# A change to a kernel

A Trainium2 kernel in Tile for eight cores. Each change is traced through the code before it is run; then its result is given, and at the end why.

## The inputs

From the reference program:

~~~python
kernel_name = 'mk_seq_preln_d1_jaxref_r4_4f9719'
~~~

The reference program's inputs, by name, type and shape, before any split over the cores:

~~~text
L0_attn_x: bfloat16 [8, 512, 256]
L0_attn_Wq: bfloat16 [256, 256]
L0_attn_bq: bfloat16 [256]
L0_attn_Wk: bfloat16 [256, 256]
L0_attn_bk: bfloat16 [256]
L0_attn_Wv: bfloat16 [256, 256]
L0_attn_bv: bfloat16 [256]
L0_attn_Wo: bfloat16 [256, 256]
L0_attn_bo: bfloat16 [256]
L0_ffn_gate_w: bfloat16 [16, 256]
L0_ffn_Wg: bfloat16 [16, 1024, 256]
L0_ffn_Wu: bfloat16 [16, 1024, 256]
L0_ffn_Wd: bfloat16 [16, 256, 1024]
L0_ffn_Sg: bfloat16 [512, 256]
L0_ffn_Su: bfloat16 [512, 256]
L0_ffn_Sd: bfloat16 [256, 512]
~~~

## The kernel

This version passes the check below.

~~~python
import numpy as np
import ml_dtypes
from concourse import mybir
import concourse.bass as bass
from concourse.libnrt import PhysicalAddress, get_dma_mask_from_physical, logical_to_physical_core_id
AF = mybir.ActivationFunctionType
ALU = mybir.AluOpType
AX = mybir.AxisListType
BF = mybir.dt.bfloat16
F32 = mybir.dt.float32
I32 = mybir.dt.int32
ALL = ("core_a", "core_b", "hbm")
RG = [list(range(8))]
NEG = -1.0e30
ROW = 144
T_SEARCH = 16
PASSES = 4
def input_shard_spec():
    return {
        "L0_attn_x": (ALL, None, None),
        "L0_ffn_Wg": (ALL, None, None),
        "L0_ffn_Wu": (ALL, None, None),
        "L0_ffn_Wd": (ALL, None, None),
    }
def _const_tables():
    p = np.arange(128)[:, None]
    cols, off = {"A": [], "B": [], "C": []}, {}
    def put(tb, name, a):
        off[name] = (tb, sum(c.shape[1] for c in cols[tb]), a.shape[1])
        cols[tb].append(a.astype(np.float32))
    put("A", "ident", (p == np.arange(128)[None]).astype(np.float32))
    put("A", "bm", (p // 16 == np.arange(8)[None]).astype(np.float32))
    put("A", "bm4", ((p % 64) // 16 == np.arange(4)[None]).astype(np.float32))
    put("A", "e0", np.repeat((p == 0), 16, 1).astype(np.float32))
    put("A", "ones", np.ones((128, 128)))
    c = np.arange(130)[None]
    r = p % 64
    band = np.where(c < 65, (c == 0) | (c - 1 >= r), (c == 65) | (c - 66 <= r))
    for name in ("mid", "0", "3"):
        hs = []
        for half in range(2):
            ok = band
            if name == "0":
                ok = ok & ~((c == 0) & ((half == 0) | (r == 0)))
                if half == 0:
                    ok = ok & ~((c > 0) & (c < 65))
            if name == "3" and half == 1:
                ok = ok & ~(c > 65)
            hs.append(np.where(ok, 0, NEG))
        put("B", "ms_" + name, np.concatenate(hs, 1))
    vb = np.zeros((128, 272))
    for i in range(16):
        vb[i, i * 17:(i + 1) * 17] = 1
    put("B", "vbm", vb)
    q = np.arange(128)[None]
    put("C", "tri", (p < q).astype(np.float32) - 1 - 1023 * (p == q))
    put("C", "pcol", p.astype(np.float32))
    put("C", "iv", np.repeat(np.arange(32), 32)[None].repeat(128, 0))
    put("C", "iu", np.repeat(32 * np.arange(16), 32)[None].repeat(128, 0))
    put("C", "jj", 128 * np.arange(32)[None].repeat(128, 0))
    return {k: np.concatenate(v, 1).astype(ml_dtypes.bfloat16) for k, v in cols.items()}, off
def kernel(tc, ins, outs):
    nc = tc.nc
    V, S, G, PE = nc.vector, nc.scalar, nc.gpsimd, nc.tensor
    ET = mybir.EngineType
    x_in = ins["L0_attn_x"]
    out = outs[0]
    tabs, off = _const_tables()
    ctab = {k: nc.inline_tensor(v, name="ctab" + k) for k, v in tabs.items()}
    fio = np.zeros((128, 2 * T_SEARCH), np.float32)
    fio[:] = np.tile(np.arange(T_SEARCH), 2)[None]
    ftab = nc.inline_tensor(fio, name="ftab")
    em = np.zeros((8, 128, 2, 16), np.float32)
    for c in range(8):
        for e in range(2):
            em[c, :, e, 2 * c + e] = 1.0
    etab = nc.inline_tensor(em.reshape(8, 128, 32), name="etab")
    pid = nc.gpsimd.partition_id()
    from contextlib import ExitStack
    with ExitStack() as st:
        sb = st.enter_context(tc.tile_pool(name="sb", bufs=1))
        wk = st.enter_context(tc.tile_pool(name="wk", bufs=2))
        ps = st.enter_context(tc.tile_pool(name="ps", bufs=1, space=bass.MemoryType.PSUM))
        dr = st.enter_context(tc.tile_pool(name="dr", bufs=1, space=bass.MemoryType.DRAM))
        def T(shape, dt, name):
            return sb.tile(shape, dt, name=name)
        def psS(dt=F32):
            return ps.tile([128, 512 if dt == F32 else 1024], dt, name="psS", tag="S", bufs=5)
        def psX(dt=F32):
            return ps.tile([128, 512 if dt == F32 else 1024], dt, name="psX", tag="mx", bufs=2)
        def psO(dt=F32):
            return ps.tile([128, 512 if dt == F32 else 1024], dt, name="psO", tag="O", bufs=1)
        def psM(dt=F32):
            flip[0] ^= 1
            return psX(dt) if flip[0] else psO(dt)
        flip = [0]
        S.preload_act_table_set("natural_log_exp_and_others")
        xt = T([128, 4, 256], BF, "xt")
        W = {n: T([128, 2, 256], BF, n) for n in ("Wq", "Wk", "Wv", "Wo")}
        cts = {k: T([128, v.shape[1]], BF, "ct" + k) for k, v in tabs.items()}
        bqc = T([128, 2], BF, "bqc")
        brow = T([1, 2, 256], BF, "brow")
        boc = T([128, 2], BF, "boc")
        bob = T([128, 256], BF, "bob")
        gw = T([16, 256], BF, "gw")
        ft = T([128, 2 * T_SEARCH], F32, "ft")
        emask = T([128, 2, 16], F32, "emask")
        def ldw(eng, n):
            eng.dma_start(out=W[n][:], in_=ins["L0_attn_" + n].rearrange("(k p) d -> p k d", p=128))
        nc.sync.dma_start(out=xt[:], in_=x_in[0].rearrange("(t p) d -> p t d", p=128))
        S.dma_start(out=cts["A"][:], in_=ctab["A"][:])
        ldw(nc.sync, "Wk")
        ldw(S, "Wq")
        nc.sync.dma_start(out=bqc[:], in_=ins["L0_attn_bq"][:].rearrange("(g p) -> p g", p=128))
        ldw(nc.sync, "Wv")
        S.dma_start(out=cts["B"][:], in_=ctab["B"][:])
        for i, n in enumerate(("bv", "bo")):
            nc.sync.dma_start(out=brow[:, i, :], in_=ins["L0_attn_" + n][:].unsqueeze(0))
        def C(name, rows=128):
            tb, o, n = off[name]
            return cts[tb][0:rows, o:o + n]
        ident, ones = C("ident"), C("ones")
        iof = ft[:, 0:2 * T_SEARCH]
        SgT = T([128, 2, 512], BF, "SgT")
        SuT = T([128, 2, 512], BF, "SuT")
        SdT = T([128, 4, 256], BF, "SdT")
        WgT = [T([128, 2, 1024], BF, f"WgT{e}") for e in range(2)]
        WuT = [T([128, 2, 1024], BF, f"WuT{e}") for e in range(2)]
        WdT = [T([128, 8, 256], BF, f"WdT{e}") for e in range(2)]
        ctr = [dr.tile([8, 4, 128, 256], BF, name=f"ctr{e}") for e in range(2)]
        ctr_flat = [c[:].rearrange("r t p d -> (r t p d)").rearrange("(a p f) -> a p f", p=128, f=2048) for c in ctr]
        zz = T([128, 2048], BF, "zz")
        late = [(SgT, ins["L0_ffn_Sg"][:]), (SuT, ins["L0_ffn_Su"][:]), (SdT, ins["L0_ffn_Sd"][:])]
        for e in range(2):
            late += [(WgT[e], ins["L0_ffn_Wg"][e]), (WuT[e], ins["L0_ffn_Wu"][e]), (WdT[e], ins["L0_ffn_Wd"][e])]
        def late_dma(n):
            for _ in range(n):
                if late:
                    a, b = late.pop(0)
                    nc.sync.dma_start_transpose(out=a[:], in_=b)
        def late_zero(a, eng=nc.sync):
            eng.dma_start(out=ctr_flat[a // 4][a % 4], in_=zz[:])
        KT = T([128, 2, 512], BF, "KT")
        KM = T([128, 2, 4, 640], BF, "KM")
        eps = T([128, 1], F32, "eps")
        Q016 = T([128, 48], BF, "Q016")
        Va = T([128, 4, 272], BF, "Va")
        Vs = T([128, 5, 272], BF, "Vs")
        VR = T([128, 2, 4, 16, 17], BF, "VR")
        cb = T([128, 6], F32, "cb")
        V.memset(eps[:], 1e-5)
        G.tensor_copy(cb[:, 2:6], C("bm4"))
        G.tensor_scalar(cb[:, 0:2], bqc[:], 0.25, None, op0=ALU.mult)
        G.memset(KM[:, :, :, 0:64], 0.0); G.memset(KM[:, :, :, 576:640], 0.0)
        G.memset(Q016[:], 0.0)
        G.memset(VR[:], 0.0)
        G.memset(zz[:], 0.0)
        G.memset(Va[:].rearrange("p t (h d) -> p t h d", d=17)[:, :, :, 16:17], 1.0)
        G.memset(Vs[0:64, 0, :], 0.0); G.memset(Vs[64:128, 4, :], 0.0)
        ldw(G, "Wo")
        G.dma_start(out=gw[:], in_=ins["L0_ffn_gate_w"][:])
        G.dma_start(out=bob[:], in_=ins["L0_attn_bo"][:].unsqueeze(0).to_broadcast([128, 256]))
        G.dma_start(out=boc[:], in_=ins["L0_attn_bo"][:].rearrange("(g p) -> p g", p=128))
        G.dma_start(out=ft[:], in_=ftab[:])
        G.dma_start(out=emask[:].rearrange("p a b -> p (a b)"), in_=etab[bass.ds(pid, 1)].rearrange("o p c -> (o p) c"))
        man = st.enter_context(ExitStack())
        man.enter_context(tc.manual_schedule(engines={ET.PE, ET.Activation, ET.DVE, ET.SP}))
        xtT = T([128, 2, 512], BF, "xtT")
        late_dma(4)
        nc.sync.dma_start_transpose(out=xtT[:], in_=x_in[0])
        late_dma(1)
        wz = T([128, 512], BF, "wz")
        V.memset(wz[:], 0.0)
        pw_ = psX()
        for _ in range(12):
            PE.matmul(pw_[:], lhsT=wz[:, 0:128], rhs=wz[:], start=True, stop=True)
        def layernorm_stats(src, mv, t, pfx):
            s6 = wk.tile([128, 6], F32, name=pfx + "s6")
            V.bn_stats(s6[:], src)
            V.bn_aggr(mv[:, t, :], s6[:])
        def rstd_of(mv, rstd, sl):
            l = wk.tile([128, 4], F32, name="lnv")
            S.activation(l[:, sl], mv[:, sl, 1], AF.Ln, bias=eps[:])
            S.activation(rstd[:, sl], l[:, sl], AF.Exp, scale=-0.5)
        mv1, rs1 = T([128, 4, 2], F32, "mv1"), T([128, 4], F32, "rs1")
        xn = T([128, 4, 256], BF, "xn")
        for t in range(4):
            layernorm_stats(xt[:, t, :], mv1, t, "a")
            rstd_of(mv1, rs1, slice(t, t + 1))
        for t in range(4):
            V.tensor_scalar(xn[:, t, :], xt[:, t, :], mv1[:, t, 0:1], rs1[:, t:t + 1], op0=ALU.subtract, op1=ALU.mult)
        xnT = T([128, 2, 512], BF, "xnT")
        pt = psM(BF)
        for t in range(4):
            for k in range(2):
                PE.transpose(pt[:, k * 512 + t * 128:k * 512 + t * 128 + 128], xn[:, t, k * 128:(k + 1) * 128], ident)
        V.tensor_copy(xnT[:].rearrange("p k t -> p (k t)"), pt[:])
        QT = T([128, 2, 512], BF, "QT")
        orow = C("ones", 1)
        def qk(g):
            pq = [psS(), psS()]
            for which, n in enumerate(("Wk", "Wq")):
                for k in range(2):
                    PE.matmul(pq[which][:], lhsT=W[n][:, k, g * 128:(g + 1) * 128], rhs=xnT[:, k, :], start=(k == 0), stop=(k == 1))
            S.activation(KT[:, g, :], pq[0][:], AF.Copy)
            S.activation(QT[:, g, :], pq[1][:], AF.Identity, scale=0.25, bias=cb[:, g:g + 1])
        def kmask(g, r0):
            for r in range(r0, r0 + 2):
                (G if (g, r0) == (1, 2) else V).tensor_scalar(KM[:, g, r, 64:576], KT[:, g, :], cb[:, 2 + r:3 + r], None, op0=ALU.mult)
        va4, vs4 = Va[:].rearrange("p t (h d) -> p t h d", d=17), Vs[:].rearrange("p t (h d) -> p t h d", d=17)
        def vproj(tp):
            pv = psS().rearrange("p (i c) -> p i c", c=256)
            for ti in range(2):
                t = 2 * tp + ti
                for k in range(2):
                    PE.matmul(pv[:, ti, :], lhsT=xnT[:, k, t * 128:(t + 1) * 128], rhs=W["Wv"][:, k, :], start=(k == 0), stop=False)
                PE.matmul(pv[:, ti, :], lhsT=orow, rhs=brow[:, 0, :], start=False, stop=True)
            if tp:
                V.tensor_copy(va4[:, 2:4, :, 0:16], pv.rearrange("p t (h d) -> p t h d", d=16))
            else:
                S.activation(va4[:, 0:2, :, 0:16], pv.rearrange("p t (h d) -> p t h d", d=16), AF.Copy)
        def vshift():
            nc.sync.dma_start(out=Vs[0:64, 1:5, :], in_=Va[64:128, 0:4, :])
            nc.sync.dma_start(out=Vs[64:128, 0:4, :], in_=Va[0:64, 0:4, :])
            G.tensor_copy(VR[0:64, 1, 0:3, 0::2], va4[0:64, 1:4, 0::2])
            G.tensor_copy(VR[64:128, 0, 1:4, 1::2], va4[64:128, 0:3, 1::2])
            G.tensor_copy(VR[0:64, 0, :, 0::2], vs4[0:64, 1:5, 0::2])
            G.tensor_copy(VR[64:128, 1, :, 1::2], vs4[64:128, 0:4, 1::2])
        bm = C("bm")
        V0 = T([16, 272], BF, "V0")
        m0, l0, rl0 = T([16, 1], F32, "m0"), T([16, 1], F32, "l0"), T([16, 1], F32, "rl0")
        P0 = T([16, 512], BF, "P0")
        P0T = T([128, 64], BF, "P0T")
        T0 = T([16, 272], BF, "T0")
        row0 = T([1, 272], BF, "row0")
        gwT = T([128, 2, 16], BF, "gwT")
        sgw = T([128, 16], F32, "sgw")
        bg = T([128, 16], F32, "bg")
        def pre_v0():
            yield "pe"
            pv0 = psX()
            PE.matmul(pv0[0:16, 0:272], lhsT=C("e0"), rhs=Va[:, 0], start=True, stop=True)
            yield "pre"
            V.tensor_tensor(V0[:], pv0[0:16, 0:272], C("vbm", 16), op=ALU.mult)
        def pre_q0():
            yield "pre"
            V.tensor_tensor(Q016[:].rearrange("p (g x) -> p g x", x=24)[:, :, 0:8], QT[:, :, 0:1].to_broadcast([128, 2, 8]), bm.unsqueeze(1).to_broadcast([128, 2, 8]), op=ALU.mult)
            yield "pe"
            p = psX()
            for g in range(2):
                PE.matmul(p[0:16, :], lhsT=Q016[:, g * 16:(g + 1) * 16], rhs=KT[:, g, :], start=(g == 0), stop=(g == 1))
            yield "pre"
            V.tensor_reduce(m0[:], p[0:16, :], axis=AX.X, op=ALU.max, negate=True)
            yield "act"
            S.activation(P0[:], p[0:16, :], AF.Exp, bias=m0[:], accum_out=l0[:])
            yield "pe"
            p = psX(BF)
            for kb in range(4):
                PE.transpose(p[:, kb * 16:(kb + 1) * 16], P0[:, kb * 128:(kb + 1) * 128], ident[0:16, 0:16])
            yield "pre"
            V.reciprocal(rl0[:], l0[:])
            V.tensor_copy(P0T[:], p[:, 0:64])
            yield "pe"
            p = psX()
            for kb in range(4):
                PE.matmul(p[0:16, 0:272], lhsT=P0T[:, kb * 16:(kb + 1) * 16], rhs=Va[:, kb], start=(kb == 0), stop=(kb == 3))
            yield "pre"
            V.scalar_tensor_tensor(T0[:], p[0:16, 0:272], rl0[:], C("vbm", 16), op0=ALU.mult, op1=ALU.mult)
            yield "pe"
            p = psX()
            PE.matmul(p[0:1, 0:272], lhsT=ones[0:16, 0:1], rhs=T0[:], start=True, stop=True)
            yield "pre"
            V.tensor_copy(row0[:], p[0:1, 0:272])
        WoT = T([128, 2, 256], BF, "WoT")
        WG = T([128, 2, 2, 16], BF, "WG")
        def pre_gw():
            yield "pe"
            pgw = psX(BF)
            for k in range(2):
                PE.transpose(pgw[:, 16 * k:16 * k + 16], gw[:, k * 128:(k + 1) * 128], ident[0:16, 0:16])
            yield "pre"
            V.tensor_copy(gwT[:].rearrange("p k e -> p (k e)"), pgw[:, 0:32])
            yield "pe"
            p = psX()
            for k in range(2):
                PE.matmul(p[:, 0:16], lhsT=ones, rhs=gwT[:, k, :], start=(k == 0), stop=(k == 1))
            yield "pre"
            V.tensor_copy(sgw[:], p[:, 0:16])
            yield "pe"
            p = psX()
            for k in range(2):
                PE.matmul(p[:, 0:16], lhsT=boc[:, k:k + 1].to_broadcast([128, 128]), rhs=gwT[:, k, :], start=(k == 0), stop=(k == 1))
            yield "pre"
            V.tensor_copy(bg[:], p[:, 0:16])
            yield "pe"
            p = psX()
            for k in range(2):
                for dk in range(2):
                    PE.matmul(p[:, 16 * k:16 * k + 16], lhsT=WoT[:, dk, k * 128:(k + 1) * 128], rhs=gwT[:, dk, :], start=(dk == 0), stop=(dk == 1))
            yield "pre"
            pk = p[:, 0:32].rearrange("p (k e) -> p k e", e=16)
            V.tensor_copy(WG[:, 0], pk)
            V.tensor_tensor(WG[:, 1], pk, WG[:, 0], op=ALU.subtract)
        def pre_wot():
            yield "pe"
            p = psX(BF)
            for dk in range(2):
                for k in range(2):
                    PE.transpose(p[:, dk * 256 + k * 128:dk * 256 + (k + 1) * 128], W["Wo"][:, k, dk * 128:(dk + 1) * 128], ident)
            yield "act"
            S.activation(WoT[:].rearrange("p a b -> p (a b)"), p[:, 0:512], AF.Copy)
        Sp, nms, sgs, ls, PTs, Os, pgTs = {}, {}, {}, {}, {}, {}, {}
        def s_chunk(c):
            b, q4 = c // 4, c % 4
            G8, j0 = q4 // 2, 2 * (q4 % 2)
            if q4 == 0:
                nms[b] = wk.tile([128, 16], F32, name="nm")
                sgs[b] = wk.tile([128, 16], F32, name="sg")
            mk = C("ms_0" if b == 0 else ("ms_3" if b == 3 else "ms_mid")).rearrange("p (h a c) -> p h a c", h=2, c=65)
            p = [psS(), psS()]
            Sp[c] = p
            for hf in range(2):
                for i in range(2):
                    PE.matmul(p[i][64 * hf:64 * hf + 64, :].rearrange("p (j a c) -> p j a c", j=2, c=128)[:, :, :, 0:65],
                              lhsT=ident[64 * i:64 * i + 64, 64 * i:64 * i + 64], rhs=mk[64 * i:64 * i + 64, hf].unsqueeze(1).to_broadcast([64, 2, 2, 65]),
                              start=True, stop=False, skip_group_check=True, tile_position=(64 * i, 64 * hf))
            for j in range(2):
                for hf in range(2):
                    for i in range(2):
                        k0 = 128 * b + 64 * hf
                        PE.matmul(p[i][64 * hf:64 * hf + 64, j * 256 + 1:j * 256 + 193],
                                  lhsT=QT[64 * i:64 * i + 64, G8, k0:k0 + 64], rhs=KM[64 * i:64 * i + 64, G8, j0 + j, k0:k0 + 192],
                                  start=False, stop=True, skip_group_check=True, tile_position=(64 * i, 64 * hf))
            for i in range(2):
                PE.matmul(p[i][:, 0:512:256], lhsT=QT[64 * i:64 * i + 64, G8, 128 * b:128 * b + 128], rhs=KM[64 * i:64 * i + 64, G8, j0:j0 + 2, 64],
                          start=False, stop=True, skip_group_check=True, tile_position=(64 * i, 0))
            nm, sg = [t[b][:, 8 * G8:8 * G8 + 8].rearrange("p (i x) -> p i x", x=4)[:, :, j0:j0 + 2] for t in (nms, sgs)]
            for i in range(2):
                V.tensor_reduce(nm[:, i], p[i][:].rearrange("p (j c) -> p j c", c=256)[:, :, 0:193], axis=AX.X, op=ALU.max, negate=True)
                V.tensor_tensor(sg[:, i], p[i][:, 0:512:256], nm[:, i], op=ALU.add)
        def e_chunk(c):
            b, q4 = c // 4, c % 4
            P = wk.tile([128, 768], BF, name="P", bufs=4)
            for rr in range(4):
                i, j = rr // 2, rr % 2
                h = 8 * (q4 // 2) + 2 * (q4 % 2) + 4 * i + j
                S.activation(P[:, rr * 192:(rr + 1) * 192], Sp[c][i][:, j * 256 + 1:j * 256 + 193], AF.Exp, bias=nms[b][:, h:h + 1])
            PT = wk.tile([128, 6, 128], BF, name="PT", bufs=6)
            PTs[c] = PT
            if c < 14:
                nc.sync.dma_start_transpose(out=PT[:], in_=P[:])
            else:
                Pl[c] = P
            if q4 == 3:
                pgb = wk.tile([128, 16], BF, name="pgb")
                S.activation(pgb[:], sgs[b][:], AF.Exp)
                pgTs[b] = pgb
        def p_tr(c):
            p = [psS(BF), psS(BF)]
            for i in range(6):
                PE.transpose(p[i // 3][:, (i % 3) * 128:(i % 3 + 1) * 128], Pl[c][:, i * 128:(i + 1) * 128], ident)
            V.tensor_copy(PTs[c][:, 0:3, :].rearrange("p a q -> p (a q)"), p[0][:, 0:384])
            if c == 14:
                V.tensor_copy(PTs[c][:, 3:6, :].rearrange("p a q -> p (a q)"), p[1][:, 0:384])
            else:
                S.activation(PTs[c][:, 3:6, :].rearrange("p a q -> p (a q)"), p[1][:, 0:384], AF.Copy)
        Pl = {}
        def pg_fin(b):
            yield "pe"
            p = (psS if b == 3 else psX)(BF)
            PE.transpose(p[0:16, 0:128], pgTs[b][:], ident)
            yield "pre"
            t = wk.tile([16, 128], BF, name="pgT")
            V.tensor_copy(t[:], p[0:16, 0:128])
            pgTs[b] = t
        def pv_chunk(c):
            b, q4 = c // 4, c % 4
            PT = PTs[c]
            if q4 == 0:
                Os[b] = psX() if b == 3 else psO()
            O = Os[b]
            for pr in range(2):
                he = 8 * (q4 // 2) + 2 * (q4 % 2) + 4 * pr
                ho = he + 1
                ce, co = slice(he * 17, he * 17 + 17), slice(ho * 17, ho * 17 + 17)
                for hf in range(2):
                    vt = Vs[:, b] if hf == 0 else Va[:, b]
                    PE.matmul(O[64 * hf:64 * hf + 64, ce], lhsT=PT[:, 3 * pr, 64 * hf:64 * hf + 64], rhs=vt[:, ce], start=(q4 == 0 and pr == 0), stop=True, skip_group_check=True, tile_position=(0, 64 * hf))
                for hf in range(2):
                    vt = Va[:, b] if hf == 0 else Vs[:, b + 1]
                    PE.matmul(O[64 * hf:64 * hf + 64, co], lhsT=PT[:, 3 * pr + 2, 64 * hf:64 * hf + 64], rhs=vt[:, co], start=False, stop=True, skip_group_check=True, tile_position=(0, 64 * hf))
                for hf in range(2):
                    PE.matmul(O[64 * hf:64 * hf + 64, he * 17:he * 17 + 34], lhsT=PT[:, 3 * pr + 1, 64 * hf:64 * hf + 64], rhs=VR[:, hf, b, he:he + 2].rearrange("p h d -> p (h d)"), start=False, stop=True, skip_group_check=True, tile_position=(0, 64 * hf))
            if q4 == 3:
                PE.matmul(O[:, 0:272], lhsT=pgTs[b][:], rhs=V0[:], start=False, stop=True, skip_group_check=True)
        x1 = T([128, 4, 256], F32, "x1")
        mv2, rs2 = T([128, 4, 2], F32, "mv2"), T([128, 4], F32, "rs2")
        xr = T([128, 4, ROW], F32, "xr")
        xn2T = T([128, 2, 512], BF, "xn2T")
        sc = T([128, 4, 16], F32, "sc")
        scs = T([128, 8, 4, 2], F32, "scs")
        exs = {}
        pws = {}
        def mm(o, l, r, start=False, stop=False):
            PE.matmul(o, lhsT=l, rhs=r, start=start, stop=stop, skip_group_check=True)
        def resid(b):
            yield "pe"
            pw = pws[b] = psO()
            mm(pw[:, 0:256], ident, xt[:, b, :], start=True)
            mm(pw[:, 0:256], orow, brow[:, 1, :])
            for k in range(2):
                mm(pw[:, 256:272], boc[:, k:k + 1].to_broadcast([128, 128]), gwT[:, k, :])
                mm(pw[:, 256:272], xtT[:, k, 128 * b:128 * b + 128], gwT[:, k, :])
        def tail_a(b):
            yield "pre"
            On = wk.tile([128, 256], BF, name="On")
            O3 = Os[b][:, 0:272].rearrange("p (h d) -> p h d", d=17)
            rec = wk.tile([128, 16, 1], F32, name="rec")
            V.reciprocal(rec[:], O3[:, :, 16:17])
            V.tensor_tensor(On[:].rearrange("p (h d) -> p h d", d=16), O3[:, :, 0:16], rec[:].to_broadcast([128, 16, 16]), op=ALU.mult)
            if b == 0:
                V.tensor_copy(On[0:1, :].rearrange("p (h d) -> p h d", d=16), row0[:].rearrange("p (h d) -> p h d", d=17)[:, :, 0:16])
            yield "pe"
            pT = (psS if b >= 2 else psX)(BF)
            for k in range(2):
                PE.transpose(pT[:, k * 128:(k + 1) * 128], On[:, k * 128:(k + 1) * 128], ident)
            yield "act"
            OT = wk.tile([128, 2, 128], BF, name="OT")
            S.activation(OT[:].rearrange("p k q -> p (k q)"), pT[:, 0:256], AF.Copy)
            yield "pe"
            pw = pws[b] if b == 3 else (psS if b >= 2 else psX)()
            pl = pw[:, 256:272]
            for k in range(2):
                mm(pw[:, 0:256], OT[:, k, :], W["Wo"][:, k, :], start=(b < 3 and k == 0), stop=(k == 1))
            if b < 3:
                for k in range(2):
                    mm(pl, xtT[:, k, 128 * b:128 * b + 128], gwT[:, k, :])
            for a in range(2):
                for k in range(2):
                    mm(pl, OT[:, k, :], WG[:, a, k, :], stop=(a == 1 and k == 1))
            yield "pre"
            s6 = wk.tile([128, 6], F32, name="bs6")
            if b < 3:
                V.tensor_tensor(x1[:, b, :], x1[:, b, :], pw[:, 0:256], op=ALU.add)
            V.bn_stats(s6[:], x1[:, b, :] if b < 3 else pw[:, 0:256])
            V.bn_aggr(mv2[:, b, :], s6[:])
            u = wk.tile([128, 16], F32, name="u", bufs=3)
            V.scalar_tensor_tensor(u[:], sgw[:], mv2[:, b, 0:1], pl, op0=ALU.mult, op1=ALU.subtract)
            if b < 3:
                V.tensor_tensor(u[:], u[:], bg[:], op=ALU.subtract)
            lm, nr = wk.tile([128, 1], F32, name="lm", bufs=3), wk.tile([128, 1], F32, name="nr", bufs=3)
            V.tensor_reduce(lm[:], u[:], axis=AX.X, op=ALU.min)
            if b == 2:
                yield "pe"
            yield "act"
            rstd_of(mv2, rs2, slice(b, b + 1))
            if b < 1:
                place(cur[0] + 1, tail_b, b, pw)
            else:
                tbs[b] = tail_b(b, pw)
                if b == 3:
                    place(cur[0] + 1, tail_x, b, pw)
            place(cur[0] + 1, tail_c, b, u, lm, nr)
        def tail_c(b, u, lm, nr):
            yield "pre"
            V.tensor_tensor(lm[:], lm[:], rs2[:, b:b + 1], op=ALU.mult)
            V.tensor_scalar(nr[:], rs2[:, b:b + 1], -1.0, None, op0=ALU.mult)
            yield "act"
            ex = wk.tile([128, 16], F32, name="ex", bufs=4)
            es = wk.tile([128, 1], F32, name="es")
            S.activation(ex[:], u[:], AF.Exp, bias=lm[:], scale=nr[:], accum_out=es[:])
            yield "pre"
            er = wk.tile([128, 1], F32, name="er", bufs=3)
            V.reciprocal(er[:], es[:])
            V.tensor_scalar(scs[:, :, b, :], ex[:].rearrange("p (s e) -> p s e", e=2), er[:], None, op0=ALU.mult)
            exs[b] = ex, er
            if b < 1:
                G.tensor_scalar(xr[:, b, 128:144], ex[:], er[:], None, op0=ALU.mult)
        tbs = {}
        def tail_x(b, pw):
            yield "act"
            S.activation(x1[:, 3, :], pw[:, 0:256], AF.Copy)
        def tail_b(b, pw):
            yield "pre"
            xn2 = xr[:, b, 0:128].bitcast(BF)
            if b >= 1:
                nb = wk.tile([128, 1], F32, name="nb")
                V.scalar_tensor_tensor(nb[:], mv2[:, b, 0:1], -1.0, rs2[:, b:b + 1], op0=ALU.mult, op1=ALU.mult)
                S.activation(xn2, x1[:, b, :], AF.Identity, bias=nb[:], scale=rs2[:, b:b + 1])
                S.activation(xr[:, b, 128:144], exs[b][0][:], AF.Copy, scale=exs[b][1][:])
            else:
                G.tensor_scalar(xn2, x1[:, b, :], mv2[:, b, 0:1], rs2[:, b:b + 1], op0=ALU.subtract, op1=ALU.mult)
            yield "pe"
            if b < 1:
                nc.sync.dma_start_transpose(out=xn2T[:, :, 128 * b:128 * b + 128], in_=xn2)
                return
            px = psX(BF)
            for k in range(2):
                PE.transpose(px[:, k * 128:(k + 1) * 128], xn2[:, k * 128:(k + 1) * 128], ident)
            yield "act"
            S.activation(xn2T[:, :, 128 * b:128 * b + 128], px[:, 0:256].rearrange("p (k q) -> p k q", q=128), AF.Copy)
        for b in range(3):
            G.tensor_tensor(x1[:, b, :], xt[:, b, :], bob[:], op=ALU.add)
        PVL = 4
        NS = 16
        cur = [0]
        SLOTS = ("pre", "act", "late", "pe")
        held = []
        agenda, fixed = {}, {}
        def place(step, f, *a):
            g = f(*a)
            rank = 0 if f.__name__.startswith(("pre", "pg")) else 5 - a[0] + (f is tail_b) + 9 * (f is tail_x) + 9 * (f is resid) - 2 * (f is tail_c and a[0] == 2)
            agenda.setdefault((step, next(g)), []).append((rank, g, (f, a[0] if a else None)))
        def run_slot(slot):
            for rank, g, f in sorted(agenda.pop((cur[0], slot), []), key=lambda x: x[0]):
                if rank == 4 and NS - 1 <= cur[0] <= NS and slot != "late":
                    held.append((rank, g, f))
                    continue
                nxt = next(g, None)
                if nxt is not None:
                    step = cur[0] + (SLOTS.index(nxt) <= SLOTS.index(slot))
                    agenda.setdefault((step, nxt), []).append((rank, g, f))
        def at(step, f, *a):
            fixed.setdefault(step, []).append((f, a))
        at(0, kmask, 0, 2)
        at(0, qk, 1)
        at(1, kmask, 1, 0)
        at(1, vproj, 0)
        at(1, vproj, 1)
        at(1, vshift)
        at(1, kmask, 1, 2)
        place(2, pre_wot)
        place(2, pre_gw)
        place(3, pre_q0)
        place(4, pre_v0)
        at(1, late_dma, 1)
        at(6, late_dma, 1)
        at(10, late_dma, 1)
        at(15, late_dma, 1)
        for b in range(4):
            if b < 3:
                place(4 * b + (5 if b == 2 else 6), pg_fin, b)
            place(4 * b + 4 + PVL if b < 3 else 17, tail_a, b)
        place(17, resid, 3)
        def early(b):
            k = (cur[0], "pe")
            (n,) = [n for n, (_, _, f) in enumerate(agenda[k]) if f == (tail_a, b)]
            rank, g, f = agenda[k].pop(n)
            assert next(g) == "act" and next(g) == "pe"
            agenda[k].append((rank, g, f))
        at(16, pv_chunk, 12)
        at(16, p_tr, 14)
        at(16, pv_chunk, 13)
        at(16, early, 2)
        at(16, lambda: list(pg_fin(3)))
        at(16, p_tr, 15)
        pvs = {s: [s - PVL] for s in range(PVL, 16)}
        pvs[16] = [14, 15]
        qk(0)
        kmask(0, 0)
        while cur[0] < 18 or agenda:
            s = cur[0]
            if s >= NS - 1:
                if s < NS:
                    s_chunk(s)
                run_slot("pre")
            else:
                run_slot("pre")
                s_chunk(s)
            if 0 <= s - 1 < NS:
                e_chunk(s - 1)
            run_slot("act")
            for f, a in fixed.get(s, []):
                f(*a)
            for c in pvs.get(s, []):
                pv_chunk(c)
            if s == NS:
                for rank, g, f in held:
                    nxt = next(g, None)
                    if nxt is not None:
                        agenda.setdefault((s + (nxt == "pre"), nxt if nxt == "pre" else "late"), []).append((rank, g, f))
                run_slot("late")
            run_slot("pe")
            cur[0] += 1
        nc.sync.dma_start(out=cts["C"][:], in_=ctab["C"][:])
        for i in range(4):
            late_zero(i)
        def xchg(o, i, sems_kind, pat, **kw):
            with tc.collective(replica_groups=RG, shared_outs=[o], sems=1) as cc:
                (recv,) = cc.sems
                inc = cc.remote_dma_broadcast_einops(o, i, remote_sem=recv, **{sems_kind: pat}, **kw)
                cc.wait_inc(recv, inc, acquire=[o])
        scr = T([128, 8, 8], F32, "scr")
        xg = dr.tile([8, 4, 128, ROW], F32, name="xg")
        xc = ExitStack()
        cc = xc.enter_context(tc.collective(replica_groups=RG, shared_outs=[scr[:], xg[:]], sems=2))
        inc_s = cc.remote_dma_broadcast_einops(scr[:], scs[:].rearrange("p s t e -> p s (t e)"), remote_sem=cc.sems[0], rearrange="R p S k -> S p R k")
        cc.wait_inc(cc.sems[0], inc_s, acquire=[scr[:]])
        hs = T([128, 4, 512], BF, "hs")
        gas, uss = {}, {}
        def sh_g(m):
            p = psS()
            for k in range(2):
                PE.matmul(p[:], lhsT=SgT[:, k, m * 128:(m + 1) * 128], rhs=xn2T[:, k, :], start=(k == 0), stop=(k == 1))
            gas[m] = wk.tile([128, 512], BF, name="gas")
            S.activation(gas[m][:], p[:], AF.Gelu)
        def sh_u(m):
            p = psS()
            for k in range(2):
                PE.matmul(p[:], lhsT=SuT[:, k, m * 128:(m + 1) * 128], rhs=xn2T[:, k, :], start=(k == 0), stop=(k == 1))
            u_ = wk.tile([128, 512], BF, name="uss")
            S.activation(u_[:], p[:], AF.Copy)
            uss[m] = u_
        def sh_m(m):
            V.tensor_tensor(hs[:, m, :], gas[m][:], uss[m][:], op=ALU.mult)
        for b in (1, 2, 3):
            next(tbs[b])
            next(tbs[b])
        inc_x = cc.remote_dma_broadcast_einops(xg[:], xr[:], remote_sem=cc.sems[1], repeat="R p t d -> S R t p d")
        sh_plan = [[], [(sh_g, 0)], [(sh_u, 0)], [(sh_g, 1), (sh_m, 0)]]
        pcf = T([128, 1], F32, "pcf")
        V.tensor_copy(pcf[:], C("pcol"))
        Ts = T_SEARCH
        thr = wk.tile([128, 2, Ts], F32, name="thr")
        V.tensor_scalar(thr[:], iof.rearrange("p (e k) -> p e k", e=2), 1.0 / Ts, None, op0=ALU.mult)
        s2 = scr[:].rearrange("p r k -> p (r k)").rearrange("p (j e) -> p j e", e=2)
        lo = T([128, 2, 1], F32, "lo")
        for ps_i in range(PASSES):
            pc = psM()
            parts = [(V, 0, 12), (V, 12, 24), (V, 24, 32)]
            cmps = []
            for E, j0, j1 in parts:
                cmp = wk.tile([128, j1 - j0, 2, Ts], BF, name=f"cmp{j0}")
                E.tensor_tensor(cmp[:], s2[:, j0:j1].unsqueeze(3).to_broadcast([128, j1 - j0, 2, Ts]), thr[:].unsqueeze(1).to_broadcast([128, j1 - j0, 2, Ts]), op=ALU.is_ge)
                cmps.append(cmp)
            seq = [(c_, j) for c_, (_, j0, j1) in enumerate(parts) for j in range(j1 - j0)]
            for n, (c_, j) in enumerate(seq):
                PE.matmul(pc[:, 0:2 * Ts], lhsT=ones, rhs=cmps[c_][:, j].rearrange("p e k -> p (e k)"), start=(n == 0), stop=(n == 31))
            if ps_i == 0:
                for b in (1, 2, 3):
                    list(tbs[b])
            for f, m in sh_plan[ps_i]:
                f(m)
            ge = wk.tile([128, 2, Ts], F32, name="ge")
            V.scalar_tensor_tensor(ge[:], pc[:, 0:2 * Ts].rearrange("p (e k) -> p e k", e=2), 512.0, thr[:], op0=ALU.is_ge, op1=ALU.mult)
            V.tensor_reduce(lo[:].rearrange("p e o -> p (e o)"), ge[:], axis=AX.X, op=ALU.max)
            if ps_i < PASSES - 1:
                thr = wk.tile([128, 2, Ts], F32, name="thr")
                V.scalar_tensor_tensor(thr[:], iof.rearrange("p (e k) -> p e k", e=2), float(Ts) ** -(ps_i + 2), lo[:].to_broadcast([128, 2, Ts]), op0=ALU.mult, op1=ALU.add)
        mk = T([128, 2, 32], BF, "mk")
        V.tensor_tensor(mk[:], s2.rearrange("p j e -> p e j"), lo[:].to_broadcast([128, 2, 32]), op=ALU.is_ge)
        pp = psM()
        mkf = mk[:].rearrange("p e j -> p (e j)")
        PE.matmul(pp[:, 64:128], lhsT=ones, rhs=mkf, start=True, stop=True, skip_group_check=True)
        PE.matmul(pp[:, 0:64], lhsT=C("tri"), rhs=mkf, start=True, stop=True, skip_group_check=True)
        inc = T([128, 64], F32, "inc")
        zb = wk.tile([128, 32], F32, name="zb")
        V.memset(zb[:], 0.0)
        for e in range(2):
            V.tensor_tensor_scan(inc[:, 32 * e:32 * e + 32], pp[:, 64 + 32 * e:96 + 32 * e], zb[:], 1023.0 - 15.5, op0=ALU.add, op1=ALU.bypass)
        posf = T([128, 64], F32, "posf")
        V.tensor_tensor(posf[:], inc[:], pp[:, 0:64], op=ALU.add)
        vb, ub = T([128, 2, 32], BF, "vb"), T([128, 2, 32], BF, "ub")
        V.tensor_scalar(ub[:].rearrange("p e j -> p (e j)"), posf[:], 1.5 * 2.0 ** 28, 1.5 * 2.0 ** 28, op0=ALU.add, op1=ALU.subtract)
        V.scalar_tensor_tensor(vb[:].rearrange("p e j -> p (e j)"), posf[:], 15.5, ub[:].rearrange("p e j -> p (e j)"), op0=ALU.add, op1=ALU.subtract)
        idx = [T([128, 4], I32, f"idx{e}") for e in range(2)]
        cc.wait_inc(cc.sems[1], inc_x, acquire=[xg[:]])
        xc.close()
        xgf = xg[:].rearrange("r t p d -> (r t p) d")
        ctf = [c[:].rearrange("r t p d -> (r t p) d") for c in ctr]
        xe = [T([128, 4, ROW], F32, f"xe{e}") for e in range(2)]
        V1, U1, pids = {}, {}, {}
        def onehots(e, hook=None):
            V1[e] = wk.tile([128, 32, 32], BF, name="V1", bufs=1)
            U1[e] = wk.tile([128, 2, 16, 32], BF, name="U1", bufs=1)
            ur = wk.tile([128, 16, 32], BF, name="ur", bufs=1)
            pids[e] = psM()
            for h in range(2):
                js = slice(16 * h, 16 * h + 16)
                V.tensor_tensor(ur[:, :, js], ub[:, e, js].unsqueeze(1).to_broadcast([128, 16, 16]), C("iu").rearrange("p (v j) -> p v j", j=32)[:, :, js], op=ALU.is_equal)
                S.activation(U1[e][:, 0, :, js], ur[:, :, js], AF.Copy, scale=pcf[:])
                V.tensor_tensor(V1[e][:, :, js], vb[:, e, js].unsqueeze(1).to_broadcast([128, 32, 16]), C("iv").rearrange("p (v j) -> p v j", j=32)[:, :, js], op=ALU.is_equal)
                V.tensor_tensor(U1[e][:, 1, :, js], ur[:, :, js], C("jj")[:, js].unsqueeze(1).to_broadcast([128, 16, 16]), op=ALU.mult)
                if e == 0:
                    sel(e, h)
        def sel(e, h):
            for j in range(16 * h, 16 * h + 16):
                PE.matmul(pids[e][0:32, 0:32], lhsT=V1[e][:, :, j], rhs=U1[e][:, :, :, j].rearrange("p w u -> p (w u)"), start=(j == 0), stop=(j == 31))
        def gather(e):
            idxf = T([32, 16], F32, f"idxf{e}")
            V.tensor_copy(idxf[:], pids[e][0:32, 0:16])
            for q in range(4):
                V.tensor_tensor(idx[e][32 * q:32 * q + 32, :], idxf[:, q::4], pids[e][0:32, 16 + q:32:4], op=ALU.add)
            for h in range(4):
                G.indirect_dma_start(out=xe[e][:, h, :], out_offset=None, in_=xgf, in_offset=bass.IndirectOffsetOnAxis(ap=idx[e][:, h:h + 1], axis=0))
        onehots(0)
        sh_u(1)
        sh_g(2)
        gather(0)
        onehots(1)
        sh_m(1)
        sh_u(2)
        sh_g(3)
        sh_u(3)
        sh_m(2)
        sh_m(3)
        ws, hTs = {}, {}
        scat = {}
        xeTs = {}
        def gu_pre(e, a):
            if a == 0:
                ws[e] = T([128, 4], F32, f"w{e}")
            xeT = xeTs[e, a] = wk.tile([128, 2, 256], BF, name="xeT", bufs=2)
            hTs[e, a] = wk.tile([128, 8, 256], BF, name="hT", bufs=2)
            pt = psM(BF)
            for h in range(2):
                for k in range(2):
                    PE.transpose(pt[:, k * 256 + h * 128:k * 256 + h * 128 + 128], xe[e][:, 2 * a + h, k * 64:(k + 1) * 64].bitcast(BF), ident)
            V.tensor_copy(xeT[:].rearrange("p k t -> p (k t)"), pt[:, 0:512])
            wsl = wk.tile([128, 2, 16], F32, name="wsl")
            V.tensor_tensor(wsl[:], xe[e][:, 2 * a:2 * a + 2, 128:144], emask[:, e:e + 1, :].to_broadcast([128, 2, 16]), op=ALU.mult)
            V.tensor_reduce(ws[e][:, 2 * a:2 * a + 2], wsl[:], axis=AX.X, op=ALU.add)
        def gu(e, a, hooks={}):
            xeT = xeTs[e, a]
            for m in range(8):
                if m in hooks:
                    hooks[m]()
                p = psS()
                for i, w_ in enumerate((WgT[e], WuT[e])):
                    for k in range(2):
                        PE.matmul(p[:, i * 256:(i + 1) * 256], lhsT=w_[:, k, m * 128:(m + 1) * 128], rhs=xeT[:, k, :], start=(k == 0), stop=(k == 1))
                ga = wk.tile([128, 256], BF, name="ga", bufs=3)
                S.activation(ga[:], p[:, 0:256], AF.Gelu)
                if e == 0 and a == 0 and m % 2:
                    late_zero(4 + m // 2, S)
                V.tensor_tensor(hTs[e, a][:, m, :], ga[:], p[:, 256:512], op=ALU.mult)
        def dn(e, a):
            for h in (2 * a, 2 * a + 1):
                p = psM()
                for m in range(8):
                    PE.matmul(p[:, 0:256], lhsT=hTs[e, a][:, m, (h % 2) * 128:(h % 2 + 1) * 128], rhs=WdT[e][:, m, :], start=(m == 0), stop=(m == 7))
                eo = wk.tile([128, 256], BF, name="eo", bufs=4)
                V.tensor_scalar(eo[:], p[:, 0:256], ws[e][:, h:h + 1], None, op0=ALU.mult)
                d = G.indirect_dma_start(out=ctf[e], out_offset=bass.IndirectOffsetOnAxis(ap=idx[e][:, h:h + 1], axis=0), in_=eo[:], in_offset=None)
                for o in scat.setdefault(e, []):
                    tc.declare_no_dep(d.ins, o, reason="the slots of one expert hold different tokens")
                scat[e].append(d.ins)
        cr = [T([128, 8, 4, 256], BF, f"cr{e}") for e in range(2)]
        fin = T([128, 4, 256], BF, "xn")
        fo = T([128, 4, 7, 256], BF, "fo")
        def sel1():
            sel(1, 0)
            sel(1, 1)
            gather(1)
        gu_pre(0, 0)
        gu(0, 0, {4: sel1, 6: lambda: gu_pre(0, 1)})
        gu(0, 1, {6: lambda: gu_pre(1, 0)})
        dn(0, 0)
        dn(0, 1)
        gu(1, 0, {5: lambda: gu_pre(1, 1)})
        xchg(cr[0][:], ctr[0][:], "rearrange", "R S t p d -> S p R t d")
        gu(1, 1)
        dn(1, 0)
        dn(1, 1)
        acc = [psS(), psS()]
        def accum(t, l, r, start=False):
            PE.matmul(acc[t // 2][:, (t % 2) * 256:(t % 2) * 256 + 256], lhsT=l, rhs=r, start=start, stop=True, skip_group_check=True)
        def add(e, t, rs):
            for r in rs:
                accum(t, ident, cr[e][:, r, t, :])
        def combine(t):
            for r in (0, 1):
                V.tensor_tensor(x1[:, t, :], x1[:, t, :], cr[1][:, r, t, :], op=ALU.add)
            add(1, t, range(2, 8))
            V.tensor_tensor(fin[:, t, :], x1[:, t, :], acc[t // 2][:, (t % 2) * 256:(t % 2) * 256 + 256], op=ALU.add)
        for r in range(3):
            V.tensor_tensor(x1[:], x1[:], cr[0][:, r], op=ALU.add)
        for t in range(4):
            for m in range(4):
                accum(t, hs[:, m, t * 128:(t + 1) * 128], SdT[:, m, :], start=(m == 0 and t % 2 == 0))
            add(0, t, range(3, 8))
        with tc.collective(replica_groups=RG, shared_outs=[cr[1][:], fo[:]], sems=10) as cc:
            def a2a1(t):
                inc = cc.remote_dma_broadcast_einops(cr[1][:, :, t, :], ctr[1][:, t], remote_sem=cc.sems[t], rearrange="R S p d -> S p R d", local_sem=cc.sems[8])
                cc.wait_inc(cc.sems[t], inc, acquire=[cr[1][:, :, t, :]])
            for t in range(2):
                a2a1(t)
            for t in range(4):
                combine(t)
                rows = slice(128 * t, 128 * t + 128)
                for arm in tc.SwitchCoreId([ET.Pool, ET.SP], n=128):
                    r, first = arm.logical % 8, arm.logical - arm.logical % 8
                    def phys(k):
                        return logical_to_physical_core_id(first + k, arm.node_id_4, trn_type="TRN2")
                    if r:
                        pa = PhysicalAddress.from_phys(phys(0), node_id=arm.node_id_4)
                        mask = get_dma_mask_from_physical(phys(r), phys(0))
                        cc.remote_dma(fo[:, t, r - 1, :], fin[:, t, :], remote_sem=cc.sems[4 + t], pid=pa.pnc, routing_id=pa.rid, dma_engine_mask=mask, local_sem=cc.sems[9])
                        if t == 3:
                            cc.wait_inc(cc.sems[9], 4 * mask.bit_count(), acquire_for_writing=[fin[:]], block_collective=True)
                    else:
                        nc.sync.dma_start(out=out[0, rows], in_=fin[:, t, :])
                        cc.wait_inc(cc.sems[4 + t], sum(get_dma_mask_from_physical(phys(k), phys(0)).bit_count() for k in range(1, 8)), acquire=[fo[:, t]])
                        nc.sync.dma_start(out=out[1:8, rows].rearrange("b p d -> p b d"), in_=fo[:, t])
                if t < 2:
                    a2a1(2 + t)
            cc.wait_inc(cc.sems[8], 4 * nc.gpsimd.remote_dma_broadcast_local_sem_inc, acquire_for_writing=[ctr[1][:]], block_collective=True)
        man.close()
~~~

## The check

Each version is built for the chip and then run in the instruction-level simulator with its race detector on. The run must end, and the outputs must be finite and agree with the reference within bounds. A version can fail by a data race, a semaphore race, a deadlock, NaN or inf, wrong values, a read of memory that it has not written, or a refusal by the build. The simulator fills memory that was never written with NaN and refuses most reads of bytes that still belong to an earlier tile. Tile gives a tile its slot at its first write; tiles of one tag take their slots in the order in which the code first writes them, while other ready work may be reordered; a deadlock over slots is found when the kernel is built.

## Change 1, to the kernel above

~~~diff
--- before.py
+++ after.py
@@ -653,6 +653,7 @@
         mkf = mk[:].rearrange("p e j -> p (e j)")
         PE.matmul(pp[:, 64:128], lhsT=ones, rhs=mkf, start=True, stop=True, skip_group_check=True)
         PE.matmul(pp[:, 0:64], lhsT=C("tri"), rhs=mkf, start=True, stop=True, skip_group_check=True)
+        sh_u(1)
         inc = T([128, 64], F32, "inc")
         zb = wk.tile([128, 32], F32, name="zb")
         V.memset(zb[:], 0.0)
@@ -684,17 +685,18 @@
                 if e == 0:
                     sel(e, h)
         def sel(e, h):
-            for j in range(16 * h, 16 * h + 16):
-                PE.matmul(pids[e][0:32, 0:32], lhsT=V1[e][:, :, j], rhs=U1[e][:, :, :, j].rearrange("p w u -> p (w u)"), start=(j == 0), stop=(j == 31))
+            for i in range(8 * h, 8 * h + 8):
+                js = slice(2 * i, 2 * i + 2)
+                PE.matmul(pids[e][0:64, 0:64], lhsT=V1[e][:, :, js].rearrange("p v j -> p j v"), rhs=U1[e][:, :, :, js].rearrange("p w u j -> p j (w u)"), start=(i == 0), stop=(i == 15))
         def gather(e):
-            idxf = T([32, 16], F32, f"idxf{e}")
-            V.tensor_copy(idxf[:], pids[e][0:32, 0:16])
+            idxf = T([32, 32], F32, f"idxf{e}")
+            V.tensor_copy(idxf[:], pids[e][32:64, 32:64])
+            V.tensor_tensor(idxf[:], idxf[:], pids[e][0:32, 0:32], op=ALU.add)
             for q in range(4):
-                V.tensor_tensor(idx[e][32 * q:32 * q + 32, :], idxf[:, q::4], pids[e][0:32, 16 + q:32:4], op=ALU.add)
+                V.tensor_tensor(idx[e][32 * q:32 * q + 32, :], idxf[:, q:16:4], idxf[:, 16 + q:32:4], op=ALU.add)
             for h in range(4):
                 G.indirect_dma_start(out=xe[e][:, h, :], out_offset=None, in_=xgf, in_offset=bass.IndirectOffsetOnAxis(ap=idx[e][:, h:h + 1], axis=0))
         onehots(0)
-        sh_u(1)
         sh_g(2)
         gather(0)
         onehots(1)
~~~

### Trace

1. The hunks in order.
 - `sh_u(1)` is added after the two `pp` matmuls. It touches PSUM tag "S" (5 slots), wk tag `uss` (2 slots), PE and ScalarE.
 - `sel` goes from 16 matmuls per half to 8, each taking two `j`. The output grows from `pids[e][0:32, 0:32]` to `[0:64, 0:64]`.
 - `gather`: `idxf{e}` grows from [32,16] to [32,32]. It is filled from `pids[e][32:64, 32:64]`, then `[0:32, 0:32]` is added, then it supplies both inputs of the `idx` add.
 - The old `sh_u(1)` after `onehots(0)` is removed.

2. `sh_u(1)` inputs. Are `SuT`, `xn2T` and the tile in `uss[1]` ready? `late` has 3+6 = 9 entries and `late_dma` is called with 4, 1, 1, 1, 1, 1 = 9, all earlier in the code. `xn2T` is completed by `list(tbs[b])` at pass 0, and `sh_plan` has already run `sh_u(0)` from the same two tensors. `def sh_u` also precedes. Closed.

3. Slot order for the move. Tag "S" allocations near it: sh_g(0), sh_u(0), sh_g(1), then sh_u(1), then sh_g(2). Between the new and old place only `psM` tiles appear (`pids[0]`), so the order within "S" is the same, and `flip` is untouched. Each "S" tile is drained by its own activation.
 `uss`: u0 takes one slot, u1 the other. u2 needs u0's slot, whose reader `sh_m(0)` ran in pass 3. `gas`: g2 needs g0's slot, also read by `sh_m(0)`. No cycle.

4. Neighbours of the moved call. On PE it follows the `pp` matmuls and precedes `sel(0,0)`; on ScalarE its Copy precedes `onehots(0)`'s `S.activation(U1...)`. It waits only on PE's own matmuls, and nothing there waits on DVE work that comes later. It now lies inside the open collective, before `cc.wait_inc(cc.sems[1], ...)`, but touches neither `xg` nor `xr`. No increment or wait moves with it.

5. `sel` shapes. `V1[e]` is [128, 32(v), 32(j)]. `[:, :, js]` as "p j v" gives [128, 2, 32], steps 1 and 32: 64 stationary columns. `U1[e][:, :, :, js]` is [128,2,16,2]; w step 512 = 16*32, so (w u) merges to 32 at step 32, giving [128, 2, 32]: 64 moving columns. Output is 64×64 fp32, 256 bytes per partition, inside one bank.
 Could the builder object to a flat 64-wide output against a moving operand of (2, 32)? The element counts agree, and both patterns step one row on dim 0 with later dims inside the row. `s_chunk` already feeds multi-dim moving patterns, though its output has matching dims. A three-dim stationary is new here. The Trainium skill's SBUF page describes operands as start plus up to four step/count pairs, which these fit. A builder check on dims is not visible; a small risk stays.

6. `sel` trips. h=0: i = 0..7, j pairs (0,1) … (14,15), all in the half written just before by `onehots` for js 0..15. h=1: i = 8..15, j up to 31. start at i=0 clears the bits over quadrants 0 and 1 of that bank; stop is at i=15. All 16 matmuls cover the same region, so accumulation is consistent. For e=1, `sel1` runs both halves after `onehots(1)`. Does anything else open a group in that bank meanwhile? `pids[e]` holds its own slot, so none does.

7. Arithmetic. Output row (j,v), column (j',w,u) sums V1[p,v,2i+j]·U1[p,w,u,2i+j']. Block j=j'=0 (rows 0–31, cols 0–31) sums the even j; block j=j'=1 (rows 32–63, cols 32–63) the odd j. Their sum is the old 32×32 result. The two cross blocks are finite and never read. Values up to 127 and 3968 are exact in bf16, and the sums are exact in fp32.

8. `gather` reads. `tensor_copy(idxf, pids[32:64, 32:64])` writes all 32×32 of `idxf`, partitions 32–63 to 0–31; `idx[e][32*q...]` shows the same start shift between quadrants already. The add takes one SBUF and one PSUM input, meeting the PSUM page's limit of one PSUM tensor input, and is element-for-element in place.
 The final add has two SBUF inputs, both starting at partition 0, so the VectorE rule on different quadrants is not touched. `idxf[:, q:16:4]` for q=3 gives 3,7,11,15; `idxf[:, 19:32:4]` gives 19,23,27,31: four each, matching `idx[e][..., 4]`. Read-after-write on DVE is through tiles, so Tile orders it.

9. Leftovers. Is any old reader of `pids` columns 16–31 left? No, the new add reads only `idxf`. `idxf` grows 64 bytes per partition per expert, negligible. V1 and U1 (bufs=1) are still released by `sel(0,1)` before `onehots(1)` rewrites them.

10. Weighing. The riskiest new access is the read of the odd block at `pids[e][32:64, 32:64]`. It is closed by the matmul writing `[0:64, 0:64]` with both operands ordered j-major, and by the following add of the even block. The remaining doubt is the builder's acceptance of the three-dim operands against a flat output. The forecast is a pass.

Verdict before the run: it passes the check (chance of passing: 85 in 100).

### Result

The version was refused by the build.

~~~text
AssertionError: matmul: the stationary operand (lhsT) lowers to [[1024, 128], [1, 2], [32, 32]], which must be a [K, M] pattern with exactly one free dimension (got 3 dims including the partition dim); slice or rearrange lhsT so its free dims merge (the compiler back end: "RHS AP can only have one free dimension")
~~~

## Trying a fix

The build refuses `lhsT` in `sel`. `V1[e]` is [128, 32, 32] with `j` innermost, so its row is 1024 elements. The changed line takes two `j` at step 1 and 32 `v` at step 32, which gives [[1024, 128], [1, 2], [32, 32]]. These merge in neither order: v-major would need a step of 2 for `v`. Step 5 saw this three-dim stationary operand but let it stand as a small risk. The old line took one `j`, hence one free dim. A repair must make the pair's 64 columns one run, j-major as `gather` expects. Storing `V1` as (j, v) at its only writer does so without another copy. No other printed stationary operand keeps two free dims.

~~~diff
--- before.py
+++ after.py
@@ -681,5 +681,5 @@
                 V.tensor_tensor(ur[:, :, js], ub[:, e, js].unsqueeze(1).to_broadcast([128, 16, 16]), C("iu").rearrange("p (v j) -> p v j", j=32)[:, :, js], op=ALU.is_equal)
                 S.activation(U1[e][:, 0, :, js], ur[:, :, js], AF.Copy, scale=pcf[:])
-                V.tensor_tensor(V1[e][:, :, js], vb[:, e, js].unsqueeze(1).to_broadcast([128, 32, 16]), C("iv").rearrange("p (v j) -> p v j", j=32)[:, :, js], op=ALU.is_equal)
+                V.tensor_tensor(V1[e][:, js, :].rearrange("p j v -> p v j"), vb[:, e, js].unsqueeze(1).to_broadcast([128, 32, 16]), C("iv").rearrange("p (v j) -> p v j", j=32)[:, :, js], op=ALU.is_equal)
                 V.tensor_tensor(U1[e][:, 1, :, js], ur[:, :, js], C("jj")[:, js].unsqueeze(1).to_broadcast([128, 16, 16]), op=ALU.mult)
                 if e == 0:
@@ -688,5 +688,5 @@
             for i in range(8 * h, 8 * h + 8):
                 js = slice(2 * i, 2 * i + 2)
-                PE.matmul(pids[e][0:64, 0:64], lhsT=V1[e][:, :, js].rearrange("p v j -> p j v"), rhs=U1[e][:, :, :, js].rearrange("p w u j -> p j (w u)"), start=(i == 0), stop=(i == 15))
+                PE.matmul(pids[e][0:64, 0:64].rearrange("p (j c) -> p j c", c=32), lhsT=V1[e][:, js, :].rearrange("p j v -> p (j v)"), rhs=U1[e][:, :, :, js].rearrange("p w u j -> p j (w u)"), start=(i == 0), stop=(i == 15))
         def gather(e):
             idxf = T([32, 32], F32, f"idxf{e}")
~~~

The stationary operand becomes one run of 64 elements at step 1. The writer still covers 32 `v` by 16 `j` per half, now through a strided output, and `sel` reads only halves already written. The output view (2, 32) matches the moving operand's dims, as in `s_chunk`, and addresses the same 64 columns. Even and odd blocks stay where `gather` reads them. The remaining risk is a build rule on the moving operand, or a fault the refusal hid in `gather`; both look small. Chance of passing: 88 in 100.

The patched version passed the check.

The run confirms that a `V1` stored j-major satisfies the build and that the batched `sel` with its new `gather` passes; the patched version was not run on a chip. The patch cures the fault and keeps the whole change, adding no wait. It gives up the unit-step write of `V1`, whose `v` and `j` steps are now 1 and 32. The (2, 32) output view was not tested alone, so its need is not proven.

## Why change 1 failed

The deciding rule is the build's, stated in its message: the stationary operand must be a [K, M] pattern with one free dimension after its dims are merged. Before the change, each `sel` matmul took a single `j`. Its stationary operand `V1[e][:, :, j]` was therefore one strided run over `v`, and the layout of `V1` could not matter.

On a chip. The build refuses this version, so no program exists and nothing reaches a chip.

The trace in hindsight. Step 5 went wrong. It reached the operand, giving "steps 1 and 32", and noted that "A three-dim stationary is new here". It then accepted it because it fits the SBUF page's start plus step/count pairs. Those describe what an operand's encoding can hold, which does not settle what the builder accepts as `lhsT`.

Steps 5 and 10 did keep a doubt about the builder. Step 10 tied it to "the three-dim operands against a flat output", while the message objects to `lhsT` alone. Step 10 ranked the odd-block read of `pids[e]` as the riskiest access. The build stopped at the stationary operand, before any such read could matter.

The printed code shows the contrast: the other stationary operands are a flat slice, a single strided run such as the old `V1[e][:, :, j]`, or one column broadcast to 128. Multi-dim patterns in `s_chunk` stand on the moving and output sides.

The block arithmetic of step 7 and the `gather` reads of step 8 hold: the patched version keeps both and passed.

To carry over. When a change batches several columns into one matmul's `lhsT`, write out the step and count of each free dim and check that they merge into one; the moving side's multi-dim patterns do not license the same for the stationary.
